# A change to a kernel

A Trainium2 kernel in raw Bass. Each change is traced through the code before it is run; then its result is given, and at the end why.

## The kernel

This version passes the check below. Parts that the changes do not touch are left out, as marked.

~~~python
from contextlib import ExitStack
# ... lines 2 to 7 stand in the diff
AX_X = mybir.AxisListType.X
B = 16
T = 126
NI = 49
D = 256
KD = D // 128
NP = 6
H = 16
G = 4
J = H // G
HD = 64
KY = H * HD // 128
ED = D // H
# ... lines 21 to 26 left out
EXTRA = 56 - BUDGET
# ... lines 28 to 41 left out
class Turn:
    def __init__(self, pair, c):
        self.pair, self.c, self.par = pair, c, c % 2
    def n(self, per=1, j=0):
        return self.pair * (2 * per) + (per * self.c + j)
    def halves(self, per, j):
        return self.pair * per + (per * (self.c // 2) + j)
    def back(self, k):
        return Turn(self.pair, self.c - k)
    def first(self):
        return isinstance(self.pair, int) and self.c == 0
def at_least(eng, sem, value):
    if isinstance(value, int) and value <= 0:
        return
    eng.wait_ge(sem, value)
def apart(eng):
    eng.nop(nofuse=True)
class Chain:
    def __init__(self, eng, sem, turn, per):
        self.eng, self.sem, self.turn, self.per, self.j = eng, sem, turn, per, 0
    def __call__(self, ins):
        self.j += 1
        assert self.j <= self.per
        ins.then_inc(self.sem, 1)
        self.eng.wait_ge(self.sem, self.turn.n(self.per, self.j))
# ... lines 67 to 72 stand in the diff
    first = depth + 1 + (n - depth - 1) % 2
    for t in range(first):
        step(Turn(0, t), stages(t))
    with eng.Fori(0, (n - first) // 2) as pair:
        for k in range(2):
            step(Turn(pair, first + k), [True] * depth)
    for t in range(n, n + depth - 1):
        step(Turn(0, t), stages(t))
def early_fusion_layer(nc, patches, txt, consts, masks_in, w_tok, b_tok, w_qkv, b_qk, b_v, w_proj, b_proj,
                       w_qk, w_v, w_out, w_l1, w_l2, b_qk_e, b_l1, vec_a, vec_b, gate_w, gate_b, out):
    top = ExitStack()
    with top:
        def sem(name):
            return top.enter_context(nc.semaphore(name))
        def sb(name, shape, dt=F32, ctx=top):
            return ctx.enter_context(nc.sbuf_tensor(name, shape, dt))
        banks = [top.enter_context(nc.psum_tensor(f"bank{i}", [128, 512], F32)) for i in range(8)]
        heads_ps, q0, q1, x0, x1 = banks[0:4], banks[4], banks[5], banks[6], banks[7]
# ... lines 91 to 102 left out
        loaded_tok = sem("loaded_tok")
        loaded_btok = sem("loaded_btok")
        loaded_wqkv = [sem(f"loaded_w{x}") for x in "qkv"]
        loaded_bqk = sem("loaded_bqk")
        loaded_bv = sem("loaded_bv")
        loaded_bproj = sem("loaded_bproj")
        loaded_proj = sem("loaded_proj")
        loaded_experts = sem("loaded_experts")
        pool_consts = sem("pool_consts")
        with ExitStack() as ph:
            def s1(name, shape, dt=F32):
                return sb("attn_" + name, shape, dt, ph)
            masks = s1("masks", [T, NM])
            wtok = s1("wtok", [128, NP, D])
            wqkv = s1("wqkv", [128, KD, 3 * H * HD])
            wproj = s1("wproj", [128, KY, D])
            btok = s1("btok", [NI, D])
            bproj = s1("bproj", [T, D])
# ... lines 121 to 126 stand in the diff
            st = s1("st", [T, 6])
            mv = s1("mv", [T, 2])
            ve = s1("ve", [T, 1])
            rstd = s1("rstd", [T, 1])
            st2 = s1("st2", [T, 6])
# ... lines 132 to 137 stand in the diff
            relu0 = s1("relu0", [T, T])
            order = s1("order", [T, T + EXTRA])
            left = s1("left", [T, T + EXTRA])
            eight = s1("eight", [T, 8])
            kept = s1("kept", [T, T])
            pen = s1("pen", [T, T])
            bm = [s1(f"bm{i}", [T, T]) for i in range(2)]
            att = s1("att", [T, G, J, T])
            nm = s1("nm", [T, G, J])
# ... lines 147 to 153 stand in the diff
            tok_done, zT_done, qkv_done = sem("tok_done"), sem("zT_done"), sem("qkv_done")
            s0_done, ff_done, S_done, T_done = sem("s0_done"), sem("ff_done"), sem("S_done"), sem("T_done")
            pv_done, yT_done, proj_done = sem("pv_done"), sem("yT_done"), sem("proj_done")
            zT_copied, q_copied, exp_done = sem("zT_copied"), sem("q_copied"), sem("exp_done")
            PT_copied, yT_copied = sem("PT_copied"), sem("yT_copied")
            h_done, stats_done, z_done = sem("h_done"), sem("stats_done"), sem("z_done")
            k_copied, v_copied, att_done, y_done = sem("k_copied"), sem("v_copied"), sem("att_done"), sem("y_done")
            relu_done, bm_done, h2_done = sem("relu_done"), sem("bm_done"), sem("h2_done")
            rstd_done, hb_done, rstd2_done = sem("rstd_done"), sem("hb_done"), sem("rstd2_done")
            ch_a, ch_t, ch_c, ch_h = sem("ch_a"), sem("ch_t"), sem("ch_c"), sem("ch_h")
            ch_pa, ch_pc = sem("ch_pa"), sem("ch_pc")
            with nc.Block() as block:
                @block.sync
                def _(sp):
                    def load(a, first=False):
                        if not first:
                            sp.wait_ge(tok_done, a.n(1, -1))
                        sp.dma_start(patch[a.par][:, :, :], patches[a.n()]).then_inc(in_patch[a.par], 16)
                        if not first:
                            sp.wait_ge(hb_done, a.n(1, -1))
                            sp.wait_ge(z_done, a.n(1, -1))
                        sp.dma_start(h[a.par][NI:T, :], txt[a.n()]).then_inc(in_txt[a.par], 16)
                    def load_w(part):
                        cols = slice(part * H * HD, (part + 1) * H * HD)
                        sp.dma_start(wqkv[:, :, cols], w_qkv[:, :, cols]).then_inc(loaded_wqkv[part], 16)
                    load(Turn(0, 0), True)
                    sp.dma_start(wtok[:, :, :], w_tok).then_inc(loaded_tok, 16)
                    load_w(0)
                    load_w(1)
                    load(Turn(0, 1), True)
                    load_w(2)
                    sp.dma_start(wproj[:, :, :], w_proj).then_inc(loaded_proj, 16)
                    with sp.Fori(0, B // 2 - 1) as pair:
                        for k in range(2):
                            load(Turn(pair, 2 + k))
# ... lines 189 to 201 stand in the diff
                            pe.wait_ge(loaded_const, 16)
                        pe.wait_ge(z_done, a.n(1, 1))
                        at_least(pe, v_copied, a.n(2, -1))
                        for c in range(KD):
                            last = nc.tensor.transpose(q0[:, c * T:(c + 1) * T], z[:, c * 128:(c + 1) * 128], idT)
                        last.then_inc(zT_done, 1)
                    def qk_fill(m, f):
                        bank = (q0, q1)[f % 2]
                        if f < 2:
                            pe.wait_ge(zT_copied, m.n(1, 1))
                            at_least(pe, v_copied, m.n(2, 0))
                            if m.first():
                                pe.wait_ge(loaded_wqkv[f], 16)
                        else:
                            pe.wait_ge((q_copied, k_copied)[f % 2], m.n(2, 1))
                        for j in range(4):
                            col = (f % 2) * H * HD + (f // 2 * 4 + j) * 128
                            for c in range(KD):
                                last = mm(bank[:, j * T:(j + 1) * T], wqkv[:, c, col:col + 128], zT[:, c, :],
                                          start=(c == 0), stop=(c == KD - 1))
                        last.then_inc(qkv_done, 1)
# ... lines 223 to 241 stand in the diff
                                last = mm(heads_ps[half * 2 + q][0:T, j * T:(j + 1) * T], qT[c.par][rows, chunk, :],
                                          kT[c.par][rows, chunk, :], start=True, stop=True)
                                if j == J - 1:
                                    last.then_inc(S_done, 1)
                    def transpose_p(c, g):
                        pe.wait_ge(exp_done, c.n(4, g + 1))
                        for j in range(J):
                            last = nc.tensor.transpose(heads_ps[g][0:T, j * T:(j + 1) * T], att[:, g, j, :], idT)
                        last.then_inc(T_done, 1)
                    def weigh_v(c, g):
                        pe.wait_ge(PT_copied, c.n(4, g + 1))
                        if g == 0:
                            pe.wait_ge(v_copied, c.n(2, 2))
                        for j in range(J):
                            head = g // 2 * 8 + 2 * j + g % 2
                            last = mm(heads_ps[g][0:T, j * (HD + 1):(j + 1) * (HD + 1)], PT[:, g, j, :],
                                      V[c.par][:, head, :], start=True, stop=True)
                        last.then_inc(pv_done, 1)
                    def transpose_y(c, f):
                        pe.wait_ge(y_done, c.n(4, 2 * f + 2))
                        for j in range(4):
                            c8 = f * 4 + j
                            last = nc.tensor.transpose(heads_ps[2 * f][:, j * T:(j + 1) * T],
# ... lines 265 to 274 stand in the diff
                        a, m, c = t, t.back(1), t.back(2)
                        if on[2]:
                            scores(c, 0)
                        if on[1]:
                            qk_fill(m, 0)
                            qk_fill(m, 1)
                        if on[2]:
                            scores(c, 1)
                        if on[1]:
                            pe.wait_ge(q_copied, m.n(2, 1))
                            pe.wait_ge(k_copied, m.n(2, 1))
                            at_least(pe, bm_done, m.n())
                            mm(x1[0:T, 0:T], qT[m.par][0:64, 0, :], kT[m.par][0:64, 0, :],
# ... lines 288 to 291 left out
                        if on[1]:
# ... lines 293 to 295 left out
                            mm(x1[0:T, 0:T], masks[:, M_UP:M_UP + T], relu0[:, :],
# ... lines 297 to 305 left out
                        if on[1]:
                            v_fill(m, 0)
                        if on[2]:
                            transpose_y(c, 0)
                            weigh_v(c, 2)
                            weigh_v(c, 3)
                        if on[1]:
                            v_fill(m, 1)
                        if on[2]:
                            transpose_y(c, 1)
                        if on[0]:
# ... lines 317 to 323 stand in the diff
                                pe.wait_ge(h2_done, c.n())
                            project(c, 0)
                            project(c, 1)
                    pipeline(pe, step, B)
                @block.vector
                def _(dve):
                    v = nc.vector
                    v.memset(order[:, T:T + EXTRA], FULL).then_inc(set_up, 1)
# ... lines 332 to 337 stand in the diff
                        dve.wait_ge(S_done, pe_count)
                        if g == 0:
                            dve.wait_ge(bm_done, c.n(1, 1))
                            at_least(dve, T_done, c.n(4, 0))
                        v.tensor_tensor(att[:, g, :, :], heads_ps[g][0:T, 0:J * T].rearrange("p (j k) -> p j k", j=J),
                                        bm[c.par][:, :].unsqueeze(1).to_broadcast([T, J, T]), ALU.add).then_inc(ch_c, 1)
                        dve.wait_ge(ch_c, c.n(8, g + 1))
                        v.tensor_reduce(nm[:, g, :], att[:, g, :, :], AX_X, ALU.max, negate=True).then_inc(att_done, 1)
                    def copy_k(m, f):
                        dve.wait_ge(qkv_done, m.n(6, 2 + 2 * f))
                        at_least(dve, S_done, m.n(4, -4))
                        v.tensor_tensor(kT[m.par][:, 4 * f:4 * f + 4, :], q1[:, 0:4 * T].rearrange("p (j k) -> p j k", j=4),
                                        bqk[:, 8 + 4 * f:12 + 4 * f].unsqueeze(2).to_broadcast([128, 4, T]),
                                        ALU.add).then_inc(k_copied, 1)
                    def copy_v(m, f):
                        dve.wait_ge(qkv_done, m.n(6, 5 + f))
                        at_least(dve, pv_done, m.n(4, -4))
                        v.tensor_tensor(V[m.par][:, 8 * f:8 * f + 8, 0:HD],
                                        (q0, q1)[f][0:T, :].rearrange("p (h d) -> p h d", d=HD),
                                        bv[:, 512 * f:512 * f + 512].rearrange("p (h d) -> p h d", d=HD),
                                        ALU.add).then_inc(v_copied, 1)
                    def outputs_of_heads(c, g):
# ... lines 360 to 362 left out
                        got = heads_ps[g][0:T, 0:J * (HD + 1)].rearrange("p (j d) -> p j d", j=J)
                        v.reciprocal(rden[:, g, :].unsqueeze(2), got[:, :, HD:HD + 1]).then_inc(ch_c, 1)
                        dve.wait_ge(ch_c, c.n(8, 4 + g + 1))
                        yv = y[:, :, :].rearrange("p (f j q) d -> p f q j d", f=2, q=2)
                        v.tensor_tensor(yv[:, g // 2, g % 2, :, :], got[:, :, 0:HD],
                                        rden[:, g, :].unsqueeze(2).to_broadcast([T, J, HD]),
                                        ALU.mult).then_inc(y_done, 1)
                    def tokens_and_stats(a):
                        link = Chain(dve, ch_a, a, 1)
                        dve.wait_ge(tok_done, a.n(1, 1))
                        at_least(dve, hb_done, a.n(1, -1))
                        v.tensor_tensor(h[a.par][0:NI, :], x0[0:NI, 0:D], btok[:, :], ALU.add).then_inc(h_done, 1)
                        dve.wait_ge(h_done, a.n(1, 1))
                        dve.wait_ge(in_txt[a.par], a.halves(16, 16))
                        at_least(dve, rstd_done, a.n())
                        apart(dve)
# ... lines 379 to 384 stand in the diff
                        at_least(dve, zT_done, a.n())
                        v.tensor_scalar(z[:, :], h[a.par][:, :], mv[:, 0:1], rstd[:, 0:1],
                                        ALU.subtract, ALU.mult).then_inc(z_done, 1)
                    def step(t, on):
                        a, m, c = t, t.back(1), t.back(2)
                        link = Chain(dve, ch_t, m, 16)
                        def take(rounds):
                            for r in rounds:
                                src = order if r == 0 else left
                                link(v.max(eight[:, :], src[:, :]))
                                link(v.match_replace(left[:, :], eight[:, :], src[:, :], TAKEN))
# ... lines 396 to 398 left out
                        if on[1]:
                            if m.first():
# ... lines 401 to 405 left out
                        if on[1]:
                            if m.first():
# ... lines 408 to 415 left out
                            link(v.scalar_tensor_tensor(out=order[:, 0:T], in0=x1[0:T, 0:T], scalar=-1.0,
                                                        in1=masks[:, M_ORDER:M_ORDER + T], op0=ALU.mult, op1=ALU.add))
                        if on[2]:
                            outputs_of_heads(c, 0)
                            outputs_of_heads(c, 1)
                        if on[1]:
                            take((0, 1))
                        if on[0]:
                            tokens_and_stats(a)
                        if on[1]:
# ... lines 426 to 441 stand in the diff
                            v.scalar_tensor_tensor(out=pen[:, :], in0=kept[:, :], scalar=OFF,
                                                   in1=masks[:, M_PEN:M_PEN + T], op0=ALU.mult,
                                                   op1=ALU.add).then_inc(ch_h, 1)
                            dve.wait_ge(ch_h, m.n(1, 1))
                            v.scalar_tensor_tensor(out=bm[m.par][:, :], in0=x1[0:T, 0:T], scalar=-1.0,
                                                   in1=pen[:, :], op0=ALU.mult, op1=ALU.add).then_inc(bm_done, 1)
                            link.end()
                        if on[2]:
                            dve.wait_ge(proj_done, c.n(1, 1))
                            dve.wait_ge(hb_done, c.n(1, 1))
                            at_least(dve, rstd2_done, c.n())
                            hc = h2[:, bass.ds(c.n(), 1), :].rearrange("p a d -> p (a d)")
                            v.tensor_tensor(hc, hc, x0[0:T, 0:D], ALU.add).then_inc(ch_h2, 1)
                            dve.wait_ge(ch_h2, c.n(2, 1))
                            apart(dve)
                            v.bn_stats(st2[:, :], hc).then_inc(ch_h2, 1)
                            dve.wait_ge(ch_h2, c.n(2, 2))
                            apart(dve)
                            v.bn_aggr(mv2[:, :], st2[:, :]).then_inc(h2_done, 1)
                    pipeline(dve, step, B)
                @block.scalar
                def _(act):
                    act.dma_start(cst[:, :], consts).then_inc(loaded_const, 16)
                    act.dma_start(btok[:, :], b_tok.partition_broadcast(NI)).then_inc(loaded_btok, 16)
# ... lines 466 to 474 stand in the diff
                    def copy_q(m, f):
                        act.wait_ge(qkv_done, m.n(6, 1 + 2 * f))
                        if f == 0:
                            at_least(act, S_done, m.n(4, -4))
                        for j in range(4):
                            last = a.activation(qT[m.par][:, 4 * f + j, :], q0[:, j * T:(j + 1) * T], ACT.Identity,
                                                bias=bqs[:, 4 * f + j:4 * f + j + 1], scale=HD ** -0.5)
                        last.then_inc(q_copied, 1)
                    def exps(c, g):
                        act.wait_ge(att_done, c.n(4, g + 1))
                        for j in range(J):
                            last = a.activation(att[:, g, j, :], att[:, g, j, :], ACT.Exp, bias=nm[:, g, j:j + 1])
                        last.then_inc(exp_done, 1)
                    def copy_pt(c, g):
                        act.wait_ge(T_done, c.n(4, g + 1))
                        if g == 0:
                            at_least(act, pv_done, c.n(4, 0))
                        a.copy(PT[:, g, :, :].rearrange("p j k -> p (j k)"), heads_ps[g][0:T, 0:J * T]).then_inc(PT_copied, 1)
                    def copy_yt(c, f):
# ... lines 494 to 500 stand in the diff
                        act.dma_start(wv[:, :, :, :], w_v).then_inc(loaded_experts, 16)
                        act.dma_start(wout[:, :, :, :], w_out).then_inc(loaded_experts, 16)
                    def step(t, on):
                        a_, m, c = t, t.back(1), t.back(2)
                        if on[2]:
                            exps(c, 0)
                            exps(c, 1)
                        if on[1]:
                            copy_q(m, 0)
                        if on[2]:
                            copy_pt(c, 0)
                            copy_pt(c, 1)
                            exps(c, 2)
# ... lines 514 to 519 stand in the diff
                            copy_yt(c, 0)
                            copy_yt(c, 1)
# ... lines 522 to 530 stand in the diff
                @block.gpsimd
                def _(pool):
# ... lines 533 to 542 stand in the diff
                            link(g.tensor_scalar(ve[:, :], mv[:, 1:2], EPS, None, ALU.add))
                            at_least(pool, z_done, a.n())
                            apart(pool)
                            g.tensor_tensor(rstd[:, :], ve[:, :], half_exp[:, :], ALU.pow).then_inc(rstd_done, 1)
# ... lines 547 to 552 stand in the diff
                            apart(pool)
                            link(g.tensor_scalar(ve2[:, :], mv2[:, 1:2], EPS, None, ALU.add))
                            mr = mr2[:, bass.ds(c.n(), 1), :].rearrange("p a d -> p (a d)")
                            apart(pool)
                            g.tensor_copy(mr[:, 0:1], mv2[:, 0:1])
                            apart(pool)
                            g.tensor_tensor(mr[:, 1:2], ve2[:, :], half_exp[:, :], ALU.pow).then_inc(rstd2_done, 1)
                    pipeline(pool, step, B)
        with ExitStack() as ph:
            def s2(name, shape, dt=F32):
                return sb("moe_" + name, shape, dt, ph)
# ... lines 564 to 584 left out
            eV = [s2(f"eV{i}", [T, H, ED + 1]) for i in range(2)]
# ... lines 586 to 592 left out
            eo = s2("eo", [T, H, ED])
# ... lines 594 to 626 left out
            def expert(eng, s):
                return eng.value_load(chosen[0:1, bass.ds(s.n(), 1)], min_val=0, max_val=E - 1)
            def vec_of(table, e, col, n):
                return table[:, bass.ds(e, 1), col:col + n].rearrange("p e n -> p (e n)")
            with nc.Block() as block:
                @block.sync
                def _(sp):
# ... lines 634 to 643 left out
                    def step(t, on):
                        a, c, o = t, t.back(2), t.back(6)
                        if on[0]:
                            e = expert(sp, a)
                            at_least(sp, qkT_mm, a.n(1, -1))
                            sp.dma_start(wqk_s[a.par][:, :, :], w_qk[bass.ds(e, 1)].rearrange("e p k n -> p (e k) n")
                                         ).then_inc(in_wqk[a.par], 16)
                        if on[2]:
                            e = expert(sp, c)
                            at_least(sp, l1_mm, c.n(2, -2))
                            sp.dma_start(wl1_s[c.par][:, :, :], w_l1[bass.ds(e, 1)].rearrange("e p k n -> p (e k) n")
                                         ).then_inc(in_wl1[c.par], 16)
                        if on[6] and o.par == 1:
                            sp.wait_ge(acc_done, o.n(1, 1))
                            b = o.halves(1, 0)
# ... lines 659 to 663 left out
                def _(pe):
                    mm = nc.tensor.matmul
                    pe.wait_ge(ones_set, 1)
                    def sums(b):
                        pe.wait_ge(ge_z, b.n(1, 1))
                        at_least(pe, ge_mean, b.n(1, -1))
                        for c in range(KD):
                            last = mm((x0, x1)[b.par][:, c:c + 1], zz[b.par][:, c * 128:(c + 1) * 128], ones[0:T, 0:1],
# ... lines 672 to 680 left out
                    for c in range(KD):
                        last = mm(x0[0:B, 0:E], mean[:, c, :], gw[:, c, :], start=(c == 0), stop=(c == KD - 1))
                    last.then_inc(ge_lg, 1)
                    pe.wait_ge(ge_diag, 1)
                    mm(x1[0:T, 0:SLOTS], ones[0:B, :], gd[:, :, :].rearrange("p b k -> p (b k)"),
# ... lines 686 to 688 left out
                    def step(t, on):
                        a, b, c = t, t.back(1), t.back(2)
                        def scores(half):
                            for j in range(J):
                                for r in (2 * half, 2 * half + 1):
                                    rows = slice(32 * r, 32 * r + 32)
                                    last = mm(heads_ps[r][0:T, j * T:(j + 1) * T], eqT[b.par][rows, j % 2, j // 2, :],
                                              ekT[b.par][rows, j // 2, :], start=True, stop=True)
                                    if j == J - 1:
                                        last.then_inc(eS, 1)
                        def project_qk(f):
                            for j in (2 * f, 2 * f + 1):
                                for k in range(KD):
                                    last = mm(x1[:, j * T:(j + 1) * T], wqk_s[a.par][:, k, j * 128:(j + 1) * 128],
# ... lines 703 to 705 left out
                        def transpose_p(r):
                            pe.wait_ge(eExp, b.n(4, r + 1))
                            for j in range(J):
                                last = nc.tensor.transpose(heads_ps[r][0:T, j * T:(j + 1) * T], eP[:, r, j, :], idT)
                            last.then_inc(eT, 1)
                        def weigh_v(r):
                            pe.wait_ge(ePTc, b.n(4, r + 1))
                            for j in range(J):
                                head = 8 * (j // 2) + 2 * r + j % 2
                                last = mm(heads_ps[r][0:T, j * (ED + 1):(j + 1) * (ED + 1)], ePT[:, r % 2, j, :],
                                          eV[b.par][:, head, :], start=True, stop=True)
                            last.then_inc(ePV, 1)
                        def linear1(f):
                            if f == 0:
                                pe.wait_ge(in_wl1[c.par], c.halves(16, 16))
# ... lines 721 to 725 left out
                            for j in range(4):
                                col = (4 * f + j) * 128
                                for k in range(KD):
                                    last = mm((q0, q1)[f][:, j * T:(j + 1) * T],
                                              wl1_s[c.par][:, k, col:col + 128],
                                              x1T[:, k, :], start=(k == 0), stop=(k == KD - 1))
                            last.then_inc(l1_mm, 1)
                        def linear2(ks):
                            for k in ks:
# ... lines 735 to 738 left out
                                last = mm(q0[0:T, 0:D], hT[:, k, :],
# ... lines 740 to 743 left out
                        if on[0] and a.par == 0:
                            pe.wait_ge(z2_done, a.halves(1, 1))
                            at_least(pe, oT_cp, b.n())
                            for k in range(KD):
                                last = nc.tensor.transpose(x0[:, k * T:(k + 1) * T], z2[:, k * 128:(k + 1) * 128], idT)
# ... lines 749 to 753 left out
                        if on[0]:
                            pe.wait_ge(z2T_copied, a.halves(1, 1))
                            pe.wait_ge(in_wqk[a.par], a.halves(16, 16))
# ... lines 757 to 763 left out
                        if on[2]:
# ... lines 765 to 767 left out
                            if on[0]:
                                pe.wait_ge(z2T_copied, a.halves(1, 1))
                            for k in range(KD):
                                last = nc.tensor.transpose(x0[:, k * T:(k + 1) * T], x1s[:, k * 128:(k + 1) * 128], idT)
                            last.then_inc(x1T_done, 1)
                        if on[0]:
                            at_least(pe, r1_done, b.n())
                            at_least(pe, v_cp, a.n())
                            for k in range(KD):
                                last = mm(q1[0:T, 0:D], z2T[:, k, :],
# ... lines 778 to 796 left out
                        if on[2]:
                            if c.first():
                                pe.wait_ge(ld_l2, 16)
                            linear2(range(0, 2))
                        if on[1]:
# ... lines 802 to 805 left out
                            if on[0]:
                                pe.wait_ge(z2T_copied, a.halves(1, 1))
                            for k in range(KD):
                                last = nc.tensor.transpose(x0[:, k * T:(k + 1) * T],
# ... lines 810 to 813 left out
                        if on[1]:
# ... lines 815 to 819 left out
                            for k in range(KD):
                                last = mm(q1[0:T, 0:D], oT[:, k, :],
# ... lines 822 to 828 left out
                def _(dve):
# ... lines 830 to 834 left out
                    def norm2(dst, b):
                        mr = mr2[:, bass.ds(b, 1), :].rearrange("p a d -> p (a d)")
                        return v.tensor_scalar(dst, h2[:, bass.ds(b, 1), :].rearrange("p a d -> p (a d)"),
                                               mr[:, 0:1], mr[:, 1:2], ALU.subtract, ALU.mult)
# ... lines 839 to 852 left out
                    v.tensor_tensor(lg[:, 0:E], x0[0:B, 0:E], gb[:, :], ALU.add).then_inc(ge_v, 1)
# ... lines 854 to 872 left out
                    def step(t, on):
                        a, b, d = t, t.back(1), t.back(3)
                        def greatest(r):
                            dve.wait_ge(eS, b.n(4, r + 1))
                            v.tensor_reduce(enm[:, r, :], heads_ps[r][0:T, 0:J * T].rearrange("p (j k) -> p j k", j=J),
# ... lines 878 to 882 left out
                        if on[3]:
# ... lines 884 to 888 left out
                            apart(dve)
                            v.bn_stats(st2b[:, :], r2[:, :]).then_inc(ch2, 1)
                            dve.wait_ge(ch2, d.n(2, 2))
                            apart(dve)
# ... lines 893 to 896 left out
                        if on[0]:
# ... lines 898 to 900 left out
                            for q in range(2):
                                v.scalar_tensor_tensor(
                                    out=eqT[a.par][:, q, :, :], in0=x1[:, 0:KD * T].rearrange("p (c k) -> p c k", c=KD),
# ... lines 904 to 906 left out
                            v.tensor_tensor(ekT[a.par][:, :, :], x1[:, KD * T:2 * KD * T].rearrange("p (c k) -> p c k", c=KD),
# ... lines 908 to 910 left out
                            v.tensor_tensor(eV[a.par][:, :, 0:ED], q1[0:T, 0:D].rearrange("p (h d) -> p h d", d=ED),
                                            vec_of(va, e, V_V, D).rearrange("p (h d) -> p h d", d=ED),
                                            ALU.add).then_inc(v_cp, 1)
                        def copy_pt(r):
                            dve.wait_ge(eT, b.n(4, r + 1))
                            at_least(dve, ePV, b.n(4, 0) if r < 2 else b.n(4, r - 1))
                            v.tensor_copy(ePT[:, r % 2, :, :].rearrange("p j k -> p (j k)"),
                                          heads_ps[r][0:T, 0:J * T]).then_inc(ePTc, 1)
                        def outputs_of_heads(r):
# ... lines 920 to 922 left out
                            got = heads_ps[r][0:T, 0:J * (ED + 1)].rearrange("p (c q d) -> p c q d", c=2, q=2)
# ... lines 924 to 939 left out
                        if on[0] and a.par == 1:
                            dve.wait_ge(z2T_done, a.halves(1, 1))
                            dve.wait_ge(zb_done, a.n(1, 1))
                            norm2(z2[:, :], a.halves(1, 1) % B).then_inc(z2_done, 1)
                        if on[1]:
# ... lines 945 to 947 left out
                            v.tensor_tensor(r1[:, :], q1[0:T, 0:D], zb[b.par][:, :], ALU.add).then_inc(ch1, 1)
                            dve.wait_ge(ch1, b.n(2, 1))
                            apart(dve)
                            v.bn_stats(st1[:, :], r1[:, :]).then_inc(ch1, 1)
                            dve.wait_ge(ch1, b.n(2, 2))
                            apart(dve)
                            v.bn_aggr(mv1[:, :], st1[:, :]).then_inc(r1_done, 1)
                            eb = expert(dve, b)
                            if b.first():
# ... lines 957 to 959 left out
                            v.tensor_scalar(r1[:, :], r1[:, :], mv1[:, 0:1], rs1[:, 0:1],
                                            ALU.subtract, ALU.mult).then_inc(ch3, 1)
# ... lines 962 to 969 left out
                def _(act):
                    a_ = nc.scalar
                    with act.Fori(0, B // 2) as pair:
                        for k in range(2):
                            b = Turn(pair, k)
                            act.wait_ge(ge_sum, b.n(1, 1))
                            a_.mul(mean[:, :, bass.ds(b.n(), 1)], (x0, x1)[k][:, 0:KD].unsqueeze(2), 1.0 / T).then_inc(ge_mean, 1)
                    act.wait_ge(ge_ntop, 1)
                    a_.activation(ex[:, :], top8[:, :], ACT.Exp, bias=ntop[:, 0:1]).then_inc(ge_ex, 1)
                    act.wait_ge(ld_bias, 32)
                    act.wait_ge(idx_in, 16)
                    def step(t, on):
                        a, b, c = t, t.back(1), t.back(2)
                        if on[0] and a.par == 0:
                            act.wait_ge(z2T_done, a.halves(1, 1))
                            at_least(act, v_mm, a.n())
                            a_.copy(z2T[:, :, :].rearrange("p c k -> p (c k)"), x0[:, 0:KD * T]).then_inc(z2T_copied, 1)
                        def exps(r):
# ... lines 988 to 990 left out
                            for j in range(J):
                                last = a_.activation(eP[:, r, j, :], heads_ps[r][0:T, j * T:(j + 1) * T], ACT.Exp,
                                                     bias=enm[:, r, j:j + 1])
                            last.then_inc(eExp, 1)
                        def hidden(f):
# ... lines 996 to 998 left out
                            for j in range(4):
                                last = a_.activation(hT[:, 4 * f + j, :], (q0, q1)[f][:, j * T:(j + 1) * T], ACT.Relu,
# ... lines 1001 to 1005 left out
                        if on[2]:
# ... lines 1007 to 1009 left out
                            a_.copy(x1T[:, :, :].rearrange("p c k -> p (c k)"), x0[:, 0:KD * T]).then_inc(x1T_cp, 1)
# ... lines 1011 to 1016 left out
                        if on[1]:
                            act.wait_ge(oT_done, b.n(1, 1))
                            at_least(act, out_mm, b.n())
                            a_.copy(oT[:, :, :].rearrange("p c k -> p (c k)"), x0[:, 0:KD * T]).then_inc(oT_cp, 1)
                    pipeline(act, step, SLOTS)
                @block.gpsimd
                def _(pool):
# ... lines 1024 to 1027 left out
                    def step(t, on):
                        a, b, c = t, t.back(1), t.back(2)
                        if on[0]:
                            e = expert(pool, a)
                            pool.wait_ge(z2_done, a.halves(1, 1))
                            at_least(pool, r1_done, a.n(1, -1))
                            apart(pool)
                            g.tensor_tensor(zb[a.par][:, :], z2[:, :], vec_of(va, e, V_OUT, D), ALU.add).then_inc(zb_done, 1)
                        if on[1]:
# ... lines 1037 to 1039 left out
                            apart(pool)
                            link(g.tensor_scalar(ve1[:, :], mv1[:, 1:2], EPS, None, ALU.add))
                            at_least(pool, x1_done, b.n())
                            apart(pool)
# ... lines 1044 to 1046 left out
                            apart(pool)
                            g.tensor_tensor(xb[:, :], x1s[:, :], vec_of(vb, e, V_L2, D), ALU.add).then_inc(xb_done, 1)
                        if on[2]:
# ... lines 1050 to 1052 left out
                            apart(pool)
                            link(g.tensor_scalar(ve2b[:, :], mv2b[:, 1:2], EPS, None, ALU.add))
                            apart(pool)
                            link(g.tensor_tensor(rs2[:, :], ve2b[:, :], half_exp[:, :], ALU.pow))
                            apart(pool)
                            link(g.tensor_scalar(r2[:, :], r2[:, :], mv2b[:, 0:1], rs2[:, 0:1], ALU.subtract, ALU.mult))
                            apart(pool)
                            link(g.tensor_tensor(r2[:, :], r2[:, :], vec_of(vb, e, V_W2, D), ALU.mult))
                            apart(pool)
                            link(g.tensor_tensor(r2[:, :], r2[:, :], vec_of(vb, e, V_B2, D), ALU.add))
                            apart(pool)
                            link(g.tensor_tensor(r2[:, :], r2[:, :], gate[:, bass.ds(c.n(), 1)].to_broadcast([T, D]), ALU.mult))
                            link.end()
                            hb = h2[:, bass.ds(c.halves(1, 0), 1), :].rearrange("p a d -> p (a d)")
                            at_least(pool, acc_done, c.n())
                            apart(pool)
                            g.tensor_tensor(hb, r2[:, :], hb, ALU.add).then_inc(acc_done, 1)
                    pipeline(pool, step, SLOTS)
def kernel(x, txt, L0_tok_W, L0_tok_b, L0_attn_W_attn, L0_attn_b_attn, L0_attn_W_proj, L0_attn_b_proj,
# ... lines 1072 to 1083 left out
    p = np.asarray(x).reshape(B, 3, 7, 16, 7, 16).transpose(0, 1, 2, 4, 3, 5).reshape(B, NI, NP, 128)
    rows, cols = np.arange(T)[:, None], np.arange(T)[None, :]
# ... lines 1086 to 1088 left out
    masks[:, M_UP:M_UP + T] = rows < cols
    masks[:, M_KEEP:M_KEEP + T] = (cols < rows) & (cols > 0)
    masks[:, M_ORDER:M_ORDER + T] = np.where(cols <= rows, 0.0, -FULL)
    masks[:, M_PEN:M_PEN + T] = np.where(cols <= rows, -OFF, -3 * OFF)
# ... lines 1093 to 1095 left out
    arrays = {
# ... lines 1097 to 1103 left out
        "b_qk": np.ascontiguousarray(np.asarray(L0_attn_b_attn)[:2 * H * HD].reshape(H, 128).T),
        "b_v": np.ascontiguousarray(np.asarray(L0_attn_b_attn)[2 * H * HD:]),
# ... lines 1106 to 1126 left out
~~~

## The check

Each version is built for the chip and then run in the instruction-level simulator with its race detector on. The run must end, and the outputs must be finite and agree with the reference within bounds. A version can fail by a data race, a semaphore race, a deadlock, NaN or inf, wrong values, a read of memory that it has not written, or a refusal by the build. The simulator fills memory that was never written with NaN and refuses most reads of bytes that still belong to an earlier tile.

## Change 1, to the kernel above

~~~diff
--- before.py
+++ after.py
@@ -2,6 +2,7 @@
 import concourse.bass as bass
 from concourse import mybir
 F32 = mybir.dt.float32
+F32R = mybir.dt.float32r
 U32 = mybir.dt.uint32
 ALU = mybir.AluOpType
 ACT = mybir.ActivationFunctionType
@@ -67,6 +68,13 @@
         apart(self.eng)
     def end(self):
         assert self.j == self.per, self.j
+def three_passes(pe, out, left, right, start, stop):
+    (lh, ll), (rh, rl) = left, right
+    pe.matmul(out, lh, rh, start=start, stop=False)
+    pe.matmul(out, lh, rl, start=False, stop=False)
+    return pe.matmul(out, ll, rh, start=False, stop=stop)
+def low_part(eng, low, whole, high):
+    return eng.tensor_tensor(low, whole, high.bitcast(F32), ALU.subtract)
 def pipeline(eng, step, n, depth=3):
     def stages(t):
         return [0 <= t - k < n for k in range(depth)]
@@ -121,6 +129,11 @@
             bqk = s1("bqk", [128, H])
             bqs = s1("bqs", [128, H // 2])
             bv = s1("bv", [T, H * HD])
+            wtok_h, wtok_l = (s1(f"wtok_{x}", [128, NP, D], F32R) for x in "hl")
+            wval_h, wval_l = (s1(f"wval_{x}", [128, KD, H * HD], F32R) for x in "hl")
+            wproj_h, wproj_l = (s1(f"wproj_{x}", [128, KY, D], F32R) for x in "hl")
+            patch_h = [s1(f"patch_h{i}", [128, NP, NI + 1], F32R) for i in range(2)]
+            patch_l = [s1(f"patch_l{i}", [128, NP, NI + 1], F32R) for i in range(2)]
             patch = [s1(f"patch{i}", [128, NP, NI]) for i in range(2)]
             h = [s1(f"h{i}", [T, D]) for i in range(2)]
             z = s1("z", [T, D])
@@ -132,6 +145,8 @@
             mv2 = s1("mv2", [T, 2])
             ve2 = s1("ve2", [T, 1])
             zT = s1("zT", [128, KD, T])
+            zT_h = s1("zT_h", [128, KD, T], F32R)
+            zT_l = s1("zT_l", [128, KD, T], F32R)
             qT = [s1(f"qT{i}", [128, H // 2, T]) for i in range(2)]
             kT = [s1(f"kT{i}", [128, H // 2, T]) for i in range(2)]
             V = [s1(f"V{i}", [T, H, HD + 1]) for i in range(2)]
@@ -147,7 +162,13 @@
             PT = s1("PT", [T, G, J, T])
             rden = s1("rden", [T, G, J])
             y = s1("y", [T, H, HD])
-            yT = s1("yT", [128, KY, T])
+            yT_h = s1("yT_h", [128, KY, T], F32R)
+            yT_l = s1("yT_l", [128, KY, T], F32R)
+            wtok_high, wtok_low = sem("wtok_high"), sem("wtok_low")
+            wval_high, wval_low = sem("wval_high"), sem("wval_low")
+            wproj_high, wproj_low = sem("wproj_high"), sem("wproj_low")
+            patch_high, patch_low = sem("patch_high"), sem("patch_low")
+            zT_high, zT_low, yT_low = sem("zT_high"), sem("zT_low"), sem("yT_low")
             in_patch = [sem(f"in_patch{i}") for i in range(2)]
             in_txt = [sem(f"in_txt{i}") for i in range(2)]
             set_up, bqs_set, ch_h2 = sem("set_up"), sem("bqs_set"), sem("ch_h2")
@@ -189,13 +210,15 @@
                 @block.tensor
                 def _(pe):
                     mm = nc.tensor.matmul
-                    pe.wait_ge(loaded_tok, 16)
                     def tokens(a):
-                        pe.wait_ge(in_patch[a.par], a.halves(16, 16))
+                        pe.wait_ge(patch_low, a.n(1, 1))
                         at_least(pe, h2_done, a.n(1, -2))
                         for c6 in range(NP):
-                            last = mm(x0[0:NI, 0:D], patch[a.par][:, c6, :], wtok[:, c6, :],
-                                      start=(c6 == 0), stop=(c6 == NP - 1))
+                            if a.first() and c6 % 2 == 0:
+                                pe.wait_ge(wtok_low, c6 // 2 + 1)
+                            last = three_passes(nc.tensor, x0[0:NI, 0:D],
+                                                (patch_h[a.par][:, c6, 0:NI], patch_l[a.par][:, c6, 0:NI]),
+                                                (wtok_h[:, c6, :], wtok_l[:, c6, :]), c6 == 0, c6 == NP - 1)
                         last.then_inc(tok_done, 1)
                     def transpose_z(a):
                         if a.first():
@@ -223,19 +246,21 @@
                     def v_fill(m, f):
                         bank = (q0, q1)[f]
                         pe.wait_ge((q_copied, k_copied)[f], m.n(2, 2))
-                        if m.first() and f == 0:
-                            pe.wait_ge(loaded_wqkv[2], 16)
-                        col = 2 * H * HD + f * 512
+                        if f == 0:
+                            pe.wait_ge(zT_low, m.n(1, 1))
+                            if m.first():
+                                pe.wait_ge(wval_low, 1)
+                        cols = slice(f * 512, f * 512 + 512)
                         for c in range(KD):
-                            last = mm(bank[0:T, :], zT[:, c, :], wqkv[:, c, col:col + 512],
-                                      start=(c == 0), stop=(c == KD - 1))
+                            last = three_passes(nc.tensor, bank[0:T, :], (zT_h[:, c, :], zT_l[:, c, :]),
+                                                (wval_h[:, c, cols], wval_l[:, c, cols]), c == 0, c == KD - 1)
                         last.then_inc(qkv_done, 1)
                     def scores(c, half):
                         if half == 0:
                             pe.wait_ge(q_copied, c.n(2, 2))
                             pe.wait_ge(k_copied, c.n(2, 2))
                             at_least(pe, y_done, c.n(4, 0))
-                            at_least(pe, yT_copied, c.n(2, 0))
+                            at_least(pe, yT_low, c.n(2, 0))
                         for j in range(J):
                             for q in range(2):
                                 rows, chunk = slice(64 * q, 64 * q + 64), half * 4 + j
@@ -265,10 +290,10 @@
                                                        y[:, 2 * c8:2 * c8 + 2, :].rearrange("p a d -> p (a d)"), idT)
                         last.then_inc(yT_done, 1)
                     def project(c, f):
-                        pe.wait_ge(yT_copied, c.n(2, f + 1))
+                        pe.wait_ge(yT_low, c.n(2, f + 1))
                         for c8 in range(f * 4, f * 4 + 4):
-                            last = mm(x0[0:T, 0:D], yT[:, c8, :], wproj[:, c8, :],
-                                      start=(c8 == 0), stop=(c8 == KY - 1))
+                            last = three_passes(nc.tensor, x0[0:T, 0:D], (yT_h[:, c8, :], yT_l[:, c8, :]),
+                                                (wproj_h[:, c8, :], wproj_l[:, c8, :]), c8 == 0, c8 == KY - 1)
                         if f == 1:
                             last.then_inc(proj_done, 1)
                     def step(t, on):
@@ -317,7 +342,7 @@
                             transpose_z(a)
                         if on[2]:
                             if c.first():
-                                pe.wait_ge(loaded_proj, 16)
+                                pe.wait_ge(wproj_low, 1)
                             if on[0]:
                                 pe.wait_ge(h_done, a.n(1, 1))
                             else:
@@ -332,6 +357,10 @@
                     for i in range(2):
                         v.memset(V[i][:, :, HD:HD + 1], 1.0).then_inc(set_up, 1)
                     dve.wait_ge(set_up, 3)
+                    dve.wait_ge(loaded_tok, 16)
+                    for k in range(0, NP, 2):
+                        dve.wait_ge(wtok_high, k // 2 + 1)
+                        low_part(v, wtok_l[:, k:k + 2, :], wtok[:, k:k + 2, :], wtok_h[:, k:k + 2, :]).then_inc(wtok_low, 1)
                     dve.wait_ge(loaded_btok, 16)
                     def biased_scores(c, g):
                         pe_count = c.n(4, g + 1)
@@ -379,6 +408,10 @@
                         link(v.bn_stats(st[:, :], h[a.par][:, :]))
                         apart(dve)
                         v.bn_aggr(mv[:, :], st[:, :]).then_inc(stats_done, 1)
+                    def low_yt(c, f):
+                        dve.wait_ge(yT_copied, c.n(2, f + 1))
+                        low_part(v, yT_l[:, 4 * f:4 * f + 4, :], heads_ps[2 * f][:, 0:4 * T].rearrange("p (c k) -> p c k", c=4),
+                                 yT_h[:, 4 * f:4 * f + 4, :]).then_inc(yT_low, 1)
                     def norm(a):
                         dve.wait_ge(stats_done, a.n(1, 1))
                         dve.wait_ge(rstd_done, a.n(1, 1))
@@ -426,16 +459,25 @@
                             take((2, 3))
                         if on[0]:
                             norm(a)
+                            if a.first():
+                                dve.wait_ge(wval_high, 1)
+                                low_part(v, wval_l[:, :, :], wqkv[:, :, 2 * H * HD:3 * H * HD], wval_h[:, :, :]).then_inc(wval_low, 1)
                         if on[1]:
                             if m.first():
+                                dve.wait_ge(wproj_high, 1)
+                                low_part(v, wproj_l[:, :, :], wproj[:, :, :], wproj_h[:, :, :]).then_inc(wproj_low, 1)
                                 dve.wait_ge(loaded_bv, 16)
                             copy_v(m, 0)
                         if on[2]:
+                            low_yt(c, 0)
                             outputs_of_heads(c, 2)
                             outputs_of_heads(c, 3)
                         if on[1]:
                             take((4,))
                             copy_v(m, 1)
+                        if on[2]:
+                            low_yt(c, 1)
+                        if on[1]:
                             take((5, 6))
                             link(v.scalar_tensor_tensor(out=kept[:, :], in0=left[:, 0:T], scalar=TAKEN,
                                                         in1=idT, op0=ALU.is_equal, op1=ALU.max))
@@ -466,9 +508,11 @@
                     act.dma_start(bproj[:, :], b_proj.partition_broadcast(T)).then_inc(loaded_bproj, 16)
                     act.dma_start(bqk[:, :], b_qk).then_inc(loaded_bqk, 16)
                     act.dma_start(masks[:, :], masks_in).then_inc(loaded_masks, 16)
-                    act.wait_ge(loaded_wqkv[1], 16)
+                    a = nc.scalar
+                    act.wait_ge(loaded_tok, 16)
+                    for k in range(0, NP, 2):
+                        a.copy(wtok_h[:, k:k + 2, :], wtok[:, k:k + 2, :]).then_inc(wtok_high, 1)
                     act.dma_start(bv[:, :], b_v.partition_broadcast(T)).then_inc(loaded_bv, 16)
-                    a = nc.scalar
                     act.wait_ge(loaded_bqk, 16)
                     a.mul(bqs[:, :], bqk[:, 0:8], HD ** -0.5).then_inc(bqs_set, 1)
                     act.wait_ge(bqs_set, 1)
@@ -494,7 +538,7 @@
                         act.wait_ge(yT_done, c.n(2, f + 1))
                         if f == 0:
                             at_least(act, proj_done, c.n())
-                        a.copy(yT[:, 4 * f:4 * f + 4, :].rearrange("p c k -> p (c k)"),
+                        a.copy(yT_h[:, 4 * f:4 * f + 4, :].rearrange("p c k -> p (c k)"),
                                heads_ps[2 * f][:, 0:4 * T]).then_inc(yT_copied, 1)
                     def load_experts():
                         act.dma_start(va[:, :, :], vec_a.partition_broadcast(T)).then_inc(loaded_experts, 16)
@@ -514,6 +558,9 @@
                             exps(c, 3)
                         if on[1]:
                             copy_q(m, 1)
+                            if m.first():
+                                act.wait_ge(loaded_proj, 16)
+                                a.copy(wproj_h[:, :, :], wproj[:, :, :]).then_inc(wproj_high, 1)
                         if on[2]:
                             copy_pt(c, 2)
                             copy_pt(c, 3)
@@ -522,9 +569,12 @@
                         if on[0]:
                             act.wait_ge(zT_done, a_.n(1, 1))
                             at_least(act, qkv_done, a_.n(6, 0))
+                            at_least(act, zT_low, a_.n())
                             a.copy(zT[:, :, :].rearrange("p c k -> p (c k)"), q0[:, 0:KD * T]).then_inc(zT_copied, 1)
-                        if c.first():
-                            act.wait_ge(loaded_proj, 16)
+                        if a_.first():
+                            act.wait_ge(loaded_wqkv[2], 16)
+                            a.copy(wval_h[:, :, :], wqkv[:, :, 2 * H * HD:3 * H * HD]).then_inc(wval_high, 1)
+                        if m.first():
                             load_experts()
                     pipeline(act, step, B)
                     act.wait_ge(loaded_experts, 48)
@@ -533,10 +583,19 @@
                     g = nc.gpsimd
                     g.memset(half_exp[:, :], -0.5).then_inc(pool_consts, 1)
                     pool.wait_ge(pool_consts, 1)
-                    pool.wait_ge(loaded_bproj, 16)
                     def step(t, on):
                         a, c = t, t.back(2)
                         if on[0]:
+                            pool.wait_ge(in_patch[a.par], a.halves(16, 16))
+                            at_least(pool, tok_done, a.n(1, -1))
+                            apart(pool)
+                            g.tensor_copy(patch_h[a.par][:, :, 0:NI], patch[a.par][:, :, :]).then_inc(patch_high, 1)
+                            pool.wait_ge(patch_high, a.n(1, 1))
+                            apart(pool)
+                            low_part(g, patch_l[a.par][:, :, 0:NI], patch[a.par][:, :, :],
+                                     patch_h[a.par][:, :, 0:NI]).then_inc(patch_low, 1)
+                            if a.first():
+                                pool.wait_ge(loaded_bproj, 16)
                             link = Chain(pool, ch_pa, a, 1)
                             pool.wait_ge(stats_done, a.n(1, 1))
                             apart(pool)
@@ -547,6 +606,12 @@
                             apart(pool)
                             g.tensor_tensor(h2[:, bass.ds(a.n(), 1), :].rearrange("p a d -> p (a d)"),
                                             h[a.par][:, :], bproj[:, :], ALU.add).then_inc(hb_done, 1)
+                            pool.wait_ge(zT_copied, a.n(1, 1))
+                            apart(pool)
+                            g.tensor_copy(zT_h[:, :, :], zT[:, :, :]).then_inc(zT_high, 1)
+                            pool.wait_ge(zT_high, a.n(1, 1))
+                            apart(pool)
+                            low_part(g, zT_l[:, :, :], zT[:, :, :], zT_h[:, :, :]).then_inc(zT_low, 1)
                         if on[2]:
                             link = Chain(pool, ch_pc, c, 1)
                             pool.wait_ge(h2_done, c.n(1, 1))
~~~

### Trace

1. The diff, hunk by hunk.
- `F32R`, `three_passes` (3 matmuls per product) and `low_part` (whole minus high) are added.
- New SBUF: `wtok_h/l`, `wval_h/l`, `wproj_h/l`, `patch_h/l` (two slots each), `zT_h/l`, and `yT_h/l` in place of `yT`.
- Eleven new semaphores, from `wtok_high` to `yT_low`.
- PE: `tokens`, `v_fill` and `project` use three passes; `scores` waits `yT_low`; the PE waits on `loaded_tok`, `loaded_wqkv[2]`, `loaded_proj` and `in_patch` go.
- DVE: low parts of wtok, wval, wproj, and `low_yt` from banks 0 and 2.
- ACT: high copies of the weights and of yT; a `zT_low` wait before the zT copy; `load_experts` at `m.first()`; the `loaded_wqkv[1]` wait goes.
- Pool: patch split at the start of a step, zT split after `hb_done`; the `loaded_bproj` wait moves.

2. Space. Growth per partition is wtok 2·6144 + wval 2·8192 + wproj 2·8192 + patch 4·1200 + zT 2·1008 + yT 4032 = 55904 bytes. The printed phase-one buffers before it come to about 104 KB, and `h2` (declared in left-out lines, B by D) adds 16 KB. The sizes of `va`, `wv`, `wout` depend on E, whose line is left out, so the total cannot be formed. It stays a residual risk and no finding.

3. Operand legality. Every fp32r operand is written by an instruction with an F32R output: `a.copy(wtok_h...)`, `g.tensor_copy(patch_h...)`, `low_part(...)`. `low_part` reads the high tile back through `bitcast(F32)`, the same 4 bytes. Output columns are 256 for tokens, 512 for v_fill (one full 2 KiB bank) and 256 for project. The stationary patch operand has 49 columns inside a 50-wide row. The Trainium skill does not state an evenness rule for it, so that remains a small doubt. `low_yt` has one PSUM input and one SBUF input, within VectorE's limit of one PSUM tensor. Pool's new operands are all in SBUF.

4. Accumulation. Do three passes clear a partial sum? `start=start` stands only on the first pass and `start=False` on the other two. For tokens c6=0 gives start once in 18 matmuls; project starts at c8=0 and continues at c8=4 for f=1. The Trainium skill's page on PSUM says a first_mm clears bits for the whole bank; there is one such matmul per group here, and nothing printed writes x0 between `project(c, 0)` and `project(c, 1)`. The sum is right.

5. wtok. ACT waits `loaded_tok`, makes three copies, each incrementing `wtok_high`. DVE waits 1, 2, 3 and subtracts chunks 0-1, 2-3, 4-5. PE at a=0 waits `wtok_low` 1 at c6=0, 2 at c6=2, 3 at c6=4. Each chunk is covered, high part included since low follows high. Neither ACT nor DVE waits on PE here, so there is no cycle.

6. Patches. At a=0 Pool waits `in_patch[0]` 16, copies, waits `patch_high` 1, subtracts, and `patch_low` becomes 1; PE waits `a.n(1, 1)` = 1. At a=2, slot 0, Pool's `tok_done` wait is 1: tokens(0) has finished reading the slot. At a=15 the wait is 14, so tokens(13) is finished. Could SP overwrite `patch[0]` while Pool reads it? SP waits the same `tok_done`, and tokens(0) itself waited for `patch_low` 1, after Pool's last read. That chain closes it. Column 49 of the padded tile is never read: both accesses slice `0:NI`.

7. Pool's same-engine chains. The skill's GPSIMD page warns that consecutive Pool instructions are not a barrier between cores. Both splits wait on the high copy's semaphore (`patch_high`, `zT_high`) before the subtract, so the warning is met.

8. zT. ACT copies zT(a) after `qkv_done` ≥ 6a and `zT_low` ≥ a. At a=1 these are 6 and 1: both v_fills of turn 0 have read `zT_h/l`, and Pool has finished reading zT. Pool then waits `zT_copied` ≥ 2 before overwriting `zT_h`, so it follows those v_fills too. `v_fill(m, 0)` waits `zT_low` ≥ m+1 and f=1 follows on the same queue. A middle turn a=8 gives 48 and 8, the same pattern. Ordered on both sides.

9. Can Pool's new wait on `zT_copied(a)` lock up? In step t it stands before Pool's on[2] work. The copy needs `z_done(a)`, whose norm needs `rstd_done(a)`, already issued by Pool in that step. ACT gets there after `copy_yt(c, 1)`, which needs y of turn c. Pool's held-back `rstd2_done` is wanted by DVE only as `at_least(dve, rstd2_done, c.n())`, the previous turn's count. PE's next tokens needs `patch_low` of the next Pool step, which follows h2_done(c) at the end of DVE's step t; PE's project(c) precedes it on PE. No cycle on printed lines.

10. wval and wproj at the start. In step 0 DVE does norm(0), then waits `wval_high`. ACT first needs `zT_done`, hence `z_done`, which norm already gave, then `loaded_wqkv[2]`, which SP issues without a wait. In step 1 DVE waits `wproj_high` before `copy_v(0, 0)`. ACT makes it after `copy_q(m, 1)`, which needs q fill 2; that fill waits only for earlier q/k copies. PE reads wval after `wval_low` and wproj in step 2 after `wproj_low`. The removed PE load waits are replaced by this ACT→DVE→PE chain.

11. yT and banks 0 and 2. `low_yt(c, f)` waits `yT_copied`, so ACT's read of the bank is over before DVE's read of that bank starts. Does PE overwrite bank 0 first? After `transpose_y(c, 0)`, `weigh_v` goes to banks 2 and 3; the next scores waits `yT_low` ≥ 2c+2, covering both f. Before f=1, `y_done` ≥ 4c+4 proves DVE has read bank 2. For rewriting `yT_h/l`, ACT waits `proj_done` ≥ c at f=0, and `low_yt` follows that ACT copy. The collision question is answered by `at_least(pe, yT_low, c.n(2, 0))`.

12. DVE order around `low_yt`. `low_yt(c, 0)` stands before `outputs_of_heads(c, 2)`. It needs `transpose_y(c, 0)`, which needs only y_done 4c+2, and ACT's `copy_pt(c, 2)` and `(c, 3)`, which need transposes of P. `low_yt(c, 1)` follows `outputs_of_heads(c, 3)` and `copy_v(m, 1)`; PE's `v_fill(m, 1)` precedes `transpose_y(c, 1)`. Progress holds, also in step 16, where on[0] is off, and step 17, where only on[2] remains.

13. Remaining moves. `loaded_bproj` is awaited at a=0 before the first `bproj` read. The dropped ACT wait on `loaded_wqkv[1]` guarded no ACT read; PE keeps its own. `load_experts` runs once at t=1, after ACT's `loaded_proj` wait. The precision kept is high·high plus both cross terms; q and k, which drive the token selection, stay in fp32.

14. Weighing. No race or cycle follows from the printed lines. The riskiest new access is DVE's second read of banks 0 and 2, closed by the `yT_low` wait in scores. What remains is build refusal by space or by an fp32r operand rule, neither established. The forecast is a pass.

Verdict before the run: it passes the check (chance of passing: 76 in 100).

### Result

The version passed the check.

## Why change 1 passed

A near version deadlocked:

~~~text
DeadlockException: Deadlock detected!
simulate(): machine quiescent with 10 timeline(s) still parked — deadlock:
  Core 0: DVE waits for ACT, ACT waits for PE, PE waits for DVE.
  The program has branches, so an instruction said to be still to come may never run.
  Core 0: DVE is stuck at I-1325 (TensorTensor, kernel.py:77): wproj_high (Sem117) is 0 and must be >= 1. ACT I-2258 (TensorCopy, kernel.py:576) would add 1, but comes 2 instructions after I-2255, where ACT is stuck.
[cut]
~~~

From that version to this one:

~~~diff
--- before.py
+++ after.py
@@ -559,4 +559,7 @@
                         if on[1]:
                             copy_q(m, 1)
+                            if m.first():
+                                act.wait_ge(loaded_proj, 16)
+                                a.copy(wproj_h[:, :, :], wproj[:, :, :]).then_inc(wproj_high, 1)
                         if on[2]:
                             copy_pt(c, 2)
@@ -573,6 +576,4 @@
                             a.copy(wval_h[:, :, :], wqkv[:, :, 2 * H * HD:3 * H * HD]).then_inc(wval_high, 1)
                         if m.first():
-                            act.wait_ge(loaded_proj, 16)
-                            a.copy(wproj_h[:, :, :], wproj[:, :, :]).then_inc(wproj_high, 1)
                             load_experts()
                     pipeline(act, step, B)
~~~

The weakest spot is the first trip of step 1, where DVE waits for `wproj_high` before it issues `copy_v(m, 0)`. In this version ACT makes that copy right after `copy_q(m, 1)`, which waits `qkv_done` ≥ 3. It needs no V copy, so DVE's wait is met.

The near version made the copy under the later `if m.first():`, behind ACT's zT copy for turn 1. That copy starts with `act.wait_ge(zT_done, a_.n(1, 1))`, a value of 2. `transpose_z` for turn 1 waits `at_least(pe, v_copied, a.n(2, -1))`, a value of 1, and only `copy_v(m, 0)` of turn 0 gives it. DVE issues that after the `low_part` on `wproj_l`.

The message names this ring: DVE waits for ACT, ACT for PE, PE for DVE. I-1325 is stuck with `wproj_high` 0, and I-2258, which would add 1, comes 2 instructions after the stuck I-2255. That I-2255 is the zT copy and that PE stands at the `v_copied` wait is likely; the printed message names neither semaphore. The rule comes from the code and message: an increment placed behind a stuck instruction on its own queue never comes.

The trace in hindsight. The forecast was right. Step 10 decided it: it placed ACT's `wproj_high` increment after `copy_q(m, 1)` and found that its inputs do not depend on the blocked DVE work. It did not name the `v_copied` wait in `transpose_z` that makes a later place fatal. Step 10 rested partly on left-out PE lines, where the second q fill is issued. Step 2 could not total the space and step 3 left a doubt over the 49-column fp32r operand; the pass settles both for this build and simulator. A run on a chip: not run.

To carry over. When one-time weight preparation is added inside a pipelined step, check what stands before the producer on its queue, and whether any of it waits, through a third engine, on work that the consumer issues only after its new wait.
